# A change to a kernel

A Trainium2 kernel in raw Bass. Each change is traced through the code before it is run; then its result is given, and at the end why.

## The inputs

From the reference program:

~~~python
kernel_name = 'mk_decoder_preln_d1_seqx_r4_f271b1'
~~~

The reference program's inputs, by name, type and shape:

~~~text
x: float32 [4, 512, 512]
ctx_2048: float32 [4, 512, 512]
mask_Bx1xS2_ff0: float32 [4, 1, 512]
L0_attn_Wq: float32 [2048, 512]
L0_attn_Wk: float32 [512, 512]
L0_attn_Wv: float32 [512, 512]
L0_attn_Wo: float32 [512, 2048]
L0_attn_q_scale: float32 [128]
L0_attn_k_scale: float32 [128]
L0_ffn_Wg: float32 [512, 8]
L0_ffn_W1: float32 [8, 512, 704]
L0_ffn_W3: float32 [8, 512, 704]
L0_ffn_W2: float32 [8, 704, 512]
L0_ffn_sw1: float32 [512, 704]
L0_ffn_sw3: float32 [512, 704]
L0_ffn_sw2: float32 [704, 512]
~~~

## The kernel

This version passes the check below. Parts that the changes do not touch are left out, as marked.

~~~python
from contextlib import ExitStack
import concourse.bass as bass
from concourse import mybir
P = 128
B, T, D = 4, 512, 512
NH, NKV, HD = 16, 4, 128
REP = NH // NKV
KC = D // P
TB = T // P
NT = B * TB
UNITS = NKV * B
LN_EPS = 1e-5
# ... lines 13 to 20 left out
NE, H = 8, 704
CAP = B * T // NE
CAP_T = CAP // P
NOBODY = 2 * B * T
HC = H // P
HT = H - HC * P
W13 = 2 * H
NS = HC + 1
# ... lines 29 to 35 left out
RMAX = bass.bass_isa.ReduceOp.max
P_OFF = [P * (j * (j + 1) // 2) for j in range(TB + 1)]
PT_OFF = {0: 0, 1: 512, 3: 896, 2: 1024}
CHUNKS = {"A": (0, 512, [0]), "B": (512, 512, [1, 3]), "C": (1024, 256, [2])}
TILES = ["q0", "v", "q1", "q2", "k", "q3", "o0", "o1", "o2", "o3"]
QKV_TILES, O_TILES = TILES[:6], TILES[6:]
PREP_START = [("q0", 5), ("v", 6)]
PREP_IN_SLOT = [[("q1", 6)], [("q2", 6), ("k", 7)], [("q3", 7)], []]
RING = 2
IN_RING = 8
EARLY_TILES = 4
FIRST_STAGE = IN_RING
class Banks:
    def __init__(self, uses, base, filled, freed):
        self.filled, self.freed = filled, freed
        self.at, seen = {}, {}
        for name, bank in uses:
# ... lines 53 to 55 left out
    def use(self, name):
        bank, n = self.at[name]
        return bank, self.base[bank] + n
def count(uses, of=range(8)):
    return {b: sum(1 for _, bank in uses if bank == b) for b in of}
def unit_uses(prep, final):
    uses = [(f"w_{t}", bank) for t, bank in PREP_START] if prep else []
    for h in range(REP):
        uses += [(f"Q{h}", 7), (f"A{h}", 4), (f"B{h}", 5), (f"C{h}", 6)]
        uses += [("V", 7)] if h == 0 else [("K", 6)] if h == 2 else []
        uses += [(f"w_{t}", bank) for t, bank in PREP_IN_SLOT[h]] if prep else []
        uses += [(f"PV{h}", 4), (f"SS{h}", 5)]
    uses += [("VT", 6), ("O0", 7), ("O1", 4), ("RK", 5), ("O2", 6), ("O3", 4)]
    if prep:
        uses += [(f"w_{t}", 4 + i % 4) for i, t in enumerate(O_TILES)]
    if final:
        uses = [u for u in uses if u[0][0] in "ABCPO"]
    return uses
def shared_uses(ahead):
# ... lines 75 to 81 stand in the diff
    uses += [("ab", 2), ("D0", 6), ("D1", 7), ("D2", 0)]
    uses += [(f"XT{t}", (4, 5, 3, 2)[t]) for t in range(TB if ahead else CAP_T)]
    return uses + [("D3", 1)]
def expert_uses(ahead):
    uses = []
    for c in range(HC):
        uses += [(f"a{c}", 2 * (c % 2)), (f"b{c}", 2 * (c % 2) + 1)]
    uses += [("ab", 2)]
    uses += [(f"XT{t}", 4 + t) for t in range(CAP_T)] if ahead else []
    return uses + [("D0", 6), ("D1", 7)]
def before_shared_uses():
    uses = []
    for t in range(TB):
        uses += [(f"QT{t}", 6 + t % 2), (f"XA{t}", 5)]
    return uses + [(f"XT{t}", t) for t in range(TB)]
def first_uses():
    w = [(f"w_{t}", 4 + i % 4) for i, t in enumerate(TILES)]
    tokens = [[(f"x{b}{t}", 4 + t) for t in range(TB)] for b in range(B)]
    uses = w[:EARLY_TILES] + tokens[0] + w[EARLY_TILES:] + [("V", 6), ("K", 7)]
    for h in range(REP):
        uses += [(f"Q{h}", 4 + h % 2)] + ([(f"SS{h - 1}", 6)] if h else [])
    uses += [(f"SS{REP - 1}", 6), ("VT", 7)] + tokens[1] + [("RK", 6)]
    return uses + tokens[2] + tokens[3]
def decoder(nc, x, ctx_in_dram, mask_dram, Wq, Wk, Wv, Wo, q_scale, k_scale, Wg, W1, W3, W2, sw1, sw3, sw2, out):
    nc_stack = ExitStack()
    with nc_stack as stack:
        def sem(name):
            return stack.enter_context(nc.semaphore(name))
# ... lines 110 to 113 left out
        def sb(name, shape, dtype):
            n = 1
            for s in shape[1:]:
                n *= s
            size = n * (2 if dtype == BF16 else 4)
            t = nc.alloc_sbuf_tensor_at(name, shape, dtype, offset=place[0])
            place[0] += size + (-size) % 32
            assert place[0] <= base + room, (name, place[0] - base - room)
            return t
        psum = [stack.enter_context(nc.psum_tensor(f"bank{i}", [P, 512], F32)) for i in range(8)]
        xres = sb("xres", [P, NT, D], F32)
        ident = sb("ident", [P, P], F32)
# ... lines 126 to 132 left out
        mean = sb("mean", [P, NT], F32)
        rstd = sb("rstd", [P, NT], F32)
        chain_v = sb("chain_v", [P, 20], F32)
        chain_t = sb("chain_t", [P, 20], F32)
        shift = nc.alloc_sbuf_tensor_at("shift", [P, NT], F32, offset=place[0])
        rowmax = sb("rowmax", [P, NT], F32)
        rowmin = sb("rowmin", [P, NT], F32)
        amax = sb("amax", [P, 4], F32)
        ctx_part = sb("ctx_part", [P, B * KC // 2], F32)
        extremes = sb("extremes", [P, 2], F32)
        f8scale = sb("f8scale", [P, 4], F32)
        common_end = place[0]
        xTh = sb("xTh", [P, KC, B * T], F32R)
        xTl = sb("xTl", [P, KC, B * T], F32R)
# ... lines 147 to 152 left out
        qTh = sb("qTh", [P, REP, T], F32R)
        qTl = sb("qTl", [P, REP, T], F32R)
        kTh = sb("kTh", [P, T], F32R)
        kTl = sb("kTl", [P, T], F32R)
# ... lines 157 to 159 left out
        oTh = sb("oTh", [P, REP, T], F32R)
        oTl = sb("oTl", [P, REP, T], F32R)
# ... lines 162 to 165 left out
        qsq = sb("qsq", [P, T], F32)
        ctx_m = nc.alloc_sbuf_tensor_at("ctx_m", [P, D // 2], F32, offset=place[0])
        ctx_q = nc.alloc_sbuf_tensor_at("ctx_q", [P, D], BF16, offset=place[0] + D // 2 * 4)
        ksq = sb("ksq", [P, T], F32)
        kraw = sb("kraw", [P, T], F32)
        vraw = sb("vraw", [P, T], F32)
# ... lines 172 to 179 left out
        first_stats = nc.alloc_sbuf_tensor_at("first_stats", [P, NT, 6], F32, offset=place[0])
        first_mv = nc.alloc_sbuf_tensor_at("first_mv", [P, NT, 2], F32, offset=place[0] + NT * 6 * 4)
# ... lines 182 to 184 left out
        w13h = sb("w13h", [P, KC * W13], F32R)
        w13l = sb("w13l", [P, KC * W13], F32R)
        w13st = sb("w13st", [P, KC * W13], F32)
        w2st = sb("w2st", [P, 2, D], F32)
        assert place[0] <= wstage_at
        w2h = sb("w2h", [P, NS, D], F32R)
        w2l = sb("w2l", [P, NS, D], F32R)
        xh = sb("xh", [P, KC, T], F32R)
        xl = sb("xl", [P, KC, T], F32R)
        hh = sb("hh", [P, NS, T], F32R)
        hl = sb("hl", [P, HC, T], F32R)
        gate_act = sb("gate_act", [P, 2, T], F32)
        hid = sb("hid", [P, 2, T], F32)
        x3n = sb("x3n", [P, TB, D], F32)
        ctxq = sb("ctxq", [P, KC, D], BF16)
# ... lines 200 to 206 stand in the diff
        wg = sb("wg", [P, KC, NE], F32)
        wgh = sb("wgh", [P, KC, NE], F32R)
        wgl = sb("wgl", [P, KC, NE], F32R)
# ... lines 210 to 215 stand in the diff
        onehot = sb("onehot", [P, TB, NE], BF16)
        pos = sb("pos", [P, TB, NE], F32)
        carry = sb("carry", [P, NE], F32)
        r_max = sb("r_max", [P, TB], F32)
        r_idx = sb("r_idx", [P, TB], F32)
        r_sum = sb("r_sum", [P, TB], F32)
        r_sel = sb("r_sel", [P, TB], F32)
# ... lines 223 to 233 left out
        ctxq_dram = nc.dram_tensor("ctxq_dram", [B * T, D], BF16, kind="Internal").ap()
        sent = nc.dram_tensor("sent", [NE * CAP, D], F32, kind="Internal").ap()
        sent_meta = nc.dram_tensor("sent_meta", [NE * CAP, 2], F32, kind="Internal").ap()
        x_shared = nc.dram_tensor("x_shared", [B * T, D], F32, kind="Internal").ap()
# ... lines 238 to 241 left out
        freed = {b: sem(f"freed{b}") for b in range(4, 8)}
# ... lines 243 to 246 left out
        mean_done = sem("mean_done")
# ... lines 248 to 270 left out
        w13_in = [sem(f"w13_in{c}") for c in range(NS)]
# ... lines 272 to 274 left out
        w2_high = sem("w2_high")
        w2_low = sem("w2_low")
        ctxq_in = sem("ctxq_in")
        mask_in = sem("mask_in")
        wg_in = sem("wg_in")
        wg_high = sem("wg_high")
        wg_low = sem("wg_low")
# ... lines 282 to 287 stand in the diff
        xh_done = sem("xh_done")
        act_done = sem("act_done")
        hh_done = sem("hh_done")
        hl_done = sem("hl_done")
        logits_less_max = sem("logits_less_max")
        logits_exp = sem("logits_exp")
# ... lines 294 to 309 left out
        def banks(u, g, prep, final=False):
            return Banks(PREP if prep else FINAL if final else UNIT,
                         {b: n_first[b] + u * n_unit[b] + g * n_prep[b] for b in range(8)}, filled, freed)
        first = Banks(FIRST, {b: 0 for b in range(8)}, filled, freed)
        BEFORE, SHARED, SHARED_LAST = before_shared_uses(), shared_uses(True), shared_uses(False)
        EXPERT, EXPERT_LAST = expert_uses(True), expert_uses(False)
        n_before, n_shared, n_shared_last, n_expert = (count(u) for u in (BEFORE, SHARED, SHARED_LAST, EXPERT))
        before = Banks(BEFORE, {b: 0 for b in range(8)}, mfull, mfree)
        def shared_banks(b, ahead):
            return Banks(SHARED if ahead else SHARED_LAST,
                         {k: n_before[k] + b * n_shared[k] for k in range(8)}, mfull, mfree)
        def expert_banks(e, ahead):
            start = {k: n_before[k] + (B - 1) * n_shared[k] + n_shared_last[k] for k in range(8)}
# ... lines 323 to 334 left out
        def high_parts(prep, final):
            names = [f"w_{t}" for t, _ in PREP_START] if prep else []
            for h in range(REP):
                probabilities = [f"A{h}", f"B{h}", f"C{h}"]
# ... lines 339 to 373 left out
        def _(sp):
# ... lines 375 to 378 left out
            def load_x(b):
                sp.dma_start(xres[:, b * TB:(b + 1) * TB, :], x_tiles[b]).then_inc(x_in[b], 16)
# ... lines 381 to 412 left out
            def load_w13(w1, w3, c, wait):
                if wait is not None:
# ... lines 415 to 420 left out
            def load_w2(w2_rows, c, wait):
                if wait is not None:
# ... lines 423 to 445 left out
            sp.wait_ge(ctxq_out, 16 * B * KC)
# ... lines 447 to 452 left out
            def store_batch(b):
                bank, n = shared_banks(b, True).use(f"D{TB - 1}")
                sp.wait_ge(mfree[bank], n + 1)
                for dst in (out_rows, x_shared):
                    sp.dma_start(dst[bass.ds(b * T, T), :].rearrange("(t p) d -> p t d", p=P),
                                 xres[:, bass.ds(b * TB, TB), :]).then_inc(x_stored, 16)
# ... lines 459 to 472 left out
            sp.wait_ge(tokens_sent, NT * 16)
            load_tokens(0)
            sp.wait_ge(meta_sent, NT * 16)
# ... lines 476 to 489 left out
        def _(pool):
            nc.gpsimd.memset(ident[:], 0.0).then_inc(pool_step, 1)
# ... lines 492 to 500 left out
            nc.gpsimd.tensor_copy(ident_b[:], ident[:]).then_inc(consts, 1)
# ... lines 502 to 512 left out
            def ctx_tile_out(i):
                pool.wait_ge(ctxq_done, i + 1)
                pool.dma_start(ctxq_dram[bass.ds(i * P, P), :], ctx_q[:, :]).then_inc(ctxq_out, 16)
# ... lines 516 to 519 left out
            pool.dma_start(sent_meta.rearrange("(p s) c -> p (s c)", p=P), zeros[:, 0:2 * NT]).then_inc(meta_zeroed, 16)
            pool.dma_start(ctx_stage[:, :], ctx_rows[0:P, :]).then_inc(ctx_in, 16)
            with pool.Fori(0, UNITS - 1) as i:
                ctx_tile_out(i)
                pool.dma_start(ctx_stage[:, :], ctx_rows[bass.ds((i + 1) * P, P), :]).then_inc(ctx_in, 16)
# ... lines 525 to 568 left out
        def _(pe):
            mm = nc.tensor.matmul
            def begin(bk, name):
                bank, n = bk.use(name)
                pe.wait_ge(bk.freed[bank], n)
                return psum[bank]
            def end(bk, name, instruction):
                instruction.then_inc(bk.filled[bk.use(name)[0]], 1)
            def landed(bk, name):
                bank, n = bk.use(name)
                pe.wait_ge(bk.freed[bank], n + 1)
            def product(dst, pairs, n=None):
                last = None
                total = 3 * len(pairs)
                i = 0
                for (lh, ll), (rh, rl) in pairs:
                    for a, b_ in ((lh, rh), (ll, rh), (lh, rl)):
                        last = mm(dst, a, b_, start=(i == 0), stop=(i == total - 1))
                        i += 1
                return last
            def weight_tile(bk, g, t, own_place=False):
# ... lines 590 to 593 left out
                else:
                    place, src = w_place(i)
                    n_before = (g - 1) * (IN_RING // RING) + i // RING if i < IN_RING else g
                    pe.wait_ge(w_in[place], (n_before + 1) * 16)
# ... lines 598 to 610 left out
            def scores(u, h, first_ever=False):
                for j in range(TB):
# ... lines 613 to 617 left out
                    mm(psum[j][:, j * P:n], ident_b[:], causal[:], start=False, stop=False,
                       skip_group_check=True)
# ... lines 620 to 680 left out
            def unit(u, g, b, b_next, prep, final):
# ... lines 682 to 685 left out
                for h in range(REP):
# ... lines 687 to 691 left out
                    for c in "ABC":
                        start, _, keys = CHUNKS[c]
                        ps = begin(bk, f"{c}{h}")
                        for s in keys:
                            for t in range(s, TB):
                                col = PT_OFF[s] - start + (t - s) * P
                                src = P_OFF[t] + s * P
                                last = nc.tensor.transpose(ps[:, col:col + P], probs[:, src:src + P], ident[:])
                        end(bk, f"{c}{h}", last)
# ... lines 701 to 710 left out
                    ps = begin(bk, f"PV{h}")
                    steps = 0
                    for s, c in ((0, "A"), (1, "B"), (3, "B"), (2, "C")):
                        landed(bk, f"{c}{h}")
                        n = (TB - s) * P
                        cols = slice(PT_OFF[s], PT_OFF[s] + n)
                        for a, p_ in ((vh, pTh), (vl, pTh), (vh, pTl)):
                            last = mm(ps[:, s * P:T], a[:, s, :], p_[:, cols], start=(steps == 0),
                                      stop=(steps == 11), skip_group_check=True)
                            steps += 1
                    end(bk, f"PV{h}", last)
# ... lines 722 to 725 left out
                for m in range(TB):
# ... lines 727 to 729 left out
                    if m == 3 and not final:
                        landed(bk, "VT")
                        pe.wait_ge(k_ready, u + 2)
                        scores(u + 1, 0)
                    ps = begin(bk, f"O{m}")
                    if m == 0:
                        landed(bk, f"PV{REP - 1}")
                    last = product(ps[:, :], [
                        ((oTh[:, h, m * P:(m + 1) * P], oTl[:, h, m * P:(m + 1) * P]),
                         (woTh[:, h, :], woTl[:, h, :])) for h in range(REP)])
                    end(bk, f"O{m}", last)
# ... lines 741 to 744 left out
            def token_quantised_blocks(bk, t, n):
                pe.wait_ge(quantised, n + 1)
                ps = begin(bk, f"QT{t}").bitcast(BF16)
                for k in range(KC):
                    last = nc.tensor.transpose(ps[:, k * P:(k + 1) * P], tokens_q[:, t % 2, k * P:(k + 1) * P],
                                               ident_b[:])
                end(bk, f"QT{t}", last)
            def cross_attention(bk, t, b):
                landed(bk, f"QT{t}")
                pe.wait_ge(ctxq_in, 16 * (b + 1))
                ps = begin(bk, f"XA{t}")
                for k in range(KC):
                    last = mm(ps[:, :], tokens_qT[:, t % 2, k, :], ctxq[:, k, :], start=(k == 0), stop=(k == KC - 1))
                end(bk, f"XA{t}", last)
            def token_blocks(bk, t):
                ps = begin(bk, f"XT{t}")
                for k in range(KC):
                    last = nc.tensor.transpose(ps[:, k * P:(k + 1) * P], x3n[:, t, k * P:(k + 1) * P], ident[:])
# ... lines 763 to 775 stand in the diff
                oh = onehot[:, :, :].rearrange("p t e -> p (t e)")
                n = TB * NE
                mm(ps[:, 0:n], tri[:], oh[:, 0:n], start=True, stop=False, skip_group_check=True)
                for s in range(1, TB):
                    mm(ps[:, s * NE:n], ones_b[:], oh[:, 0:n - s * NE], start=False, stop=False,
                       skip_group_check=True)
                for t in range(TB):
                    last = mm(ps[:, n:n + NE], ones_b[:], oh[:, t * NE:(t + 1) * NE], start=False,
                              stop=(t == TB - 1), skip_group_check=True)
                end(bk, "CS", last)
            def hidden_products(bk, n_tok, n_set, between):
                def part(name, c, cols):
                    ps = begin(bk, name)
                    pe.wait_ge(w13_low, n_set * NS + c + 1)
                    high, low = w13_chunk(w13h, c), w13_chunk(w13l, c)
                    steps = 0
                    for k in range(KC):
                        for w, x_ in ((high, xh), (low, xh), (high, xl)):
                            last = mm(ps[:, 0:n_tok], w[:, k, cols], x_[:, k, 0:n_tok],
                                      start=(steps == 0), stop=(steps == 3 * KC - 1))
                            steps += 1
                    end(bk, name, last)
# ... lines 798 to 802 left out
            def down(bk, m, n_set, n_body):
                ps = begin(bk, f"D{m}")
                rows = slice(m * P, (m + 1) * P)
                for c in range(HC):
                    if m == 0:
                        pe.wait_ge(w2_low, n_set * NS + c + 1)
                        pe.wait_ge(hl_done, n_body * NS + c + 1)
                    for i, (a, w) in enumerate(((hh, w2h), (hl, w2h), (hh, w2l))):
                        mm(ps[:, :], a[:, c, rows], w[:, c, :], start=(c + i == 0), stop=False)
                if m == 0:
                    pe.wait_ge(w2_low, (n_set + 1) * NS)
                    pe.wait_ge(hl_done, n_body * NS + NS)
                mm(ps[:, :], hh[:, HC, rows], w2h[:, HC, :], start=False, stop=False)
                end(bk, f"D{m}", mm(ps[:, :], hh[:, HC, rows], w2l[:, HC, :], start=False, stop=True))
# ... lines 817 to 822 left out
            for t in range(TB):
                landed(before, f"XT{t}")
            pe.wait_ge(wg_low, 1)
            pe.wait_ge(route_consts, 5)
            def shared(b, ahead):
                bk = shared_banks(b, ahead)
                def between(c):
# ... lines 830 to 835 stand in the diff
                            token_quantised_blocks(bk, c, (b + 1) * TB + c)
                        if c:
                            cross_attention(bk, c - 1, b + 1)
                hidden_products(bk, T, 0, between)
                down(bk, 0, 0, b)
                down(bk, 1, 0, b)
# ... lines 842 to 849 left out
                for t in range(TB if ahead else CAP_T):
                    landed(bk, f"XT{t}")
# ... lines 852 to 854 left out
            def expert(e, ahead):
# ... lines 856 to 863 left out
                if ahead:
                    for t in range(CAP_T):
                        landed(bk, f"XT{t}")
# ... lines 867 to 870 left out
        def _(act):
            A = nc.scalar.activation
            def full(bk, name):
                bank, n = bk.use(name)
                act.wait_ge(bk.filled[bank], n + 1)
                return psum[bank]
            def high(dst, src):
                A(dst, src, ACT.Copy).then_inc(hi_done, 1)
            def weight_tile(bk, t):
                full(bk, f"w_{t}")
                high(w_dst(t, True), blocks(bk.use(f"w_{t}")[0]))
            def query_head(bk, h, ready_ss):
                ps = full(bk, f"Q{h}")
                high(qTh[:, h, :], ps[:, :])
                ready_ss()
                A(qsq[:], ps[:, :], ACT.Square).then_inc(sq_done, 1)
            def keep(bk, name, dst, sq=None):
                ps = full(bk, name)
                bank = bk.use(name)[0]
                last = A(dst[:], ps[:, :], ACT.Copy)
                if sq is not None:
                    last = A(sq[:], ps[:, :], ACT.Square)
                last.then_inc(bk.freed[bank], 1)
            def normed_keys_high(bk):
                bank, n = bk.use("RK")
                act.wait_ge(bk.freed[bank], n + 1)
                high(kTh[:], kraw[:])
            def w13_high_part(c, n):
                act.wait_ge(w13_in[c], 32 * (n + 1))
                A(w13_chunk(w13h, c), w13_chunk(w13st, c), ACT.Copy).then_inc(w13_high, 1)
            def softmax_exp(u, h):
                for j in range(TB):
# ... lines 903 to 905 left out
                    A(probs[:, P_OFF[j]:P_OFF[j + 1]], psum[j][:, 0:(j + 1) * P], ACT.Exp,
                      bias=nbias[:, c:c + 1], scale=sc[:, c:c + 1],
                      accum_out=rowsum[:, c:c + 1]).then_inc(exp_done, 1)
            def normalise(b, t):
                i = b * TB + t
                act.wait_ge(mean_done, b + 1)
                if i >= 2:
                    full(first, f"x{(i - 2) // TB}{(i - 2) % TB}")
                A(xn[:, i % 2, :], xres[:, i, :], ACT.Identity, bias=shift[:, i:i + 1],
                  scale=rstd[:, i:i + 1]).then_inc(xn_done, 1)
            def ctx_magnitudes(i):
                act.wait_ge(ctx_all_in[i % 4], 16 * (i // 4 + 1))
                A(ctx_all[:, i % 4, :, :], ctx_all[:, i % 4, :, :], ACT.Abs).then_inc(ctx_abs, 1)
            for name, bank in FIRST:
                if name[0] == "w":
                    weight_tile(first, name[2:])
                elif name[0] == "x":
# ... lines 923 to 929 left out
                    full(first, name)
# ... lines 931 to 937 left out
                elif name[0] == "Q":
                    h = int(name[1])
                    query_head(first, h, lambda: full(first, f"SS{h - 1}") if h else None)
                    ctx_magnitudes(h)
                elif name == "VT":
                    full(first, "VT")
# ... lines 944 to 946 left out
            act.wait_ge(ctx_read, B * KC // 2)
            def unit(u, g, b, b_next, prep, final):
# ... lines 949 to 952 left out
                for h in range(REP):
                    if h == 0 and not final:
                        query_head(bk, 0, lambda: None)
                    for c in "ABC":
                        start, n, _ = CHUNKS[c]
                        ps = full(bk, f"{c}{h}")
# ... lines 959 to 961 left out
                    if not final:
                        if h:
                            query_head(bk, h, lambda: full(bk, f"SS{h - 1}"))
# ... lines 965 to 972 left out
                    ps = full(bk, f"PV{h}")
# ... lines 974 to 977 left out
                if not final:
                    full(bk, "VT")
                    high(vh[:, :, :], blocks(bk.use("VT")[0]))
                    normed_keys_high(bk)
                    softmax_exp(u + 1, 0)
                if prep:
                    for t in O_TILES:
                        weight_tile(bk, t)
            units(act, unit)
# ... lines 987 to 992 stand in the diff
                    .then_inc(bk.freed[bk.use(f"QT{t}")[0]], 1)
            def tokens_high(bk, t):
                full(bk, f"XT{t}")
                A(xh[:, :, t * P:(t + 1) * P], blocks(bk.use(f"XT{t}")[0]), ACT.Copy).then_inc(xh_done, 1)
            def router_exp(b):
                act.wait_ge(logits_less_max, b + 1)
                A(le[:, :, :], lt[:, :, :], ACT.Exp).then_inc(logits_exp, 1)
            def hidden_act(bk, c, n_tok):
                name, rows = (f"a{c}", P) if c < HC else ("ab", HT)
                ps = full(bk, name)
                last = A(gate_act[0:rows, c % 2, 0:n_tok], ps[0:rows, 0:n_tok], ACT.Silu)
                last.then_inc(bk.freed[bk.use(name)[0]] if c < HC else act_done, 1)
            def hidden_high(bk, c, n_tok):
                rows = P if c < HC else HT
                bank, n = bk.use(f"b{c}" if c < HC else "ab")
# ... lines 1008 to 1030 stand in the diff
                if ahead:
                    for t in range(TB):
                        tokens_high(bk, t)
                else:
                    w13_high_part(HC, 1)
                    for t in range(CAP_T):
                        tokens_high(bk, t)
# ... lines 1038 to 1040 left out
            def expert(e, ahead):
                bk = expert_banks(e, ahead)
                for c in range(NS):
                    hidden_act(bk, c, CAP)
                    w2_high_part(c, e + 1)
# ... lines 1046 to 1056 left out
        def _(dve):
            V = nc.vector
            def full(bk, name):
                bank, n = bk.use(name)
                dve.wait_ge(bk.filled[bank], n + 1)
                return psum[bank]
            def low(bk, name, dst, src, hi_src, hi_count):
                dve.wait_ge(hi_done, hi_count)
                V.tensor_tensor(dst, src, hi_src.bitcast(F32), ALU.subtract)\
                    .then_inc(bk.freed[bk.use(name)[0]], 1)
# ... lines 1067 to 1069 left out
            def flat(ap):
                return ap.rearrange("p a d -> p (a d)")
            def inverse_root(y, n, src, scale, eps):
                v, t = chain_v[:, 0:n], chain_t[:, 0:n]
                V.tensor_scalar(v, src, scale, eps, ALU.mult, ALU.add)
# ... lines 1075 to 1077 left out
                V.tensor_scalar(y.bitcast(I32), y.bitcast(I32), -1.0, float(0x5F3759DF), ALU.mult, ALU.add)
                for _ in range(3):
                    dve.drain()
                    V.tensor_tensor(t, v, y, ALU.mult)
                    dve.drain()
                    V.tensor_tensor(t, t, y, ALU.mult)
                    dve.drain()
                    V.tensor_scalar(t, t, -0.5, 1.5, ALU.mult, ALU.add)
                    dve.drain()
                    last = V.tensor_tensor(y, y, t, ALU.mult)
                dve.drain()
                return last
            def tile_stats(tile, t, stats=stats):
                V.bn_stats(stats[:, t, :], flat(xres[:, bass.ds(tile, 1), :]))
            def finish_norm(t0, n=TB, stats=stats, mv=mv):
                dve.drain()
                for t in range(n):
                    V.bn_aggr(mv[:, t, :], stats[:, t, :])
                dve.drain()
                V.tensor_copy(mean[:, bass.ds(t0, n)], flat(mv[:, 0:n, 0:1]))
                inverse_root(rstd[:, bass.ds(t0, n)], n, flat(mv[:, 0:n, 1:2]), 1.0, LN_EPS)
            def layer_norm_rows(t0):
                for t in range(TB):
                    tile_stats(t0 + t, t)
                finish_norm(t0)
# ... lines 1103 to 1105 left out
            def take_sums(bk, h):
                ps = full(bk, f"SS{h}")
                V.tensor_copy(ss[:, 4 * h:4 * h + (8 if h == REP - 1 else 4)],
                              ps[:, 0:8 if h == REP - 1 else 4]).then_inc(bk.freed[bk.use(f"SS{h}")[0]], 1)
            def key_norms():
                dve.drain()
                inverse_root(sc[:, :], 20, ss[:, :], 1.0 / HD, QK_EPS)
                V.tensor_scalar(sc[:, 0:16], sc[:, 0:16], SCALE, None, ALU.mult).then_inc(norms_done, 1)
            def normed_keys(bk):
                ps = full(bk, "RK")
                V.scalar_tensor_tensor(out=kraw[:], in0=kraw[:], scalar=qk_scale[:, 0:1], in1=ps[:, :],
                                       op0=ALU.mult, op1=ALU.mult).then_inc(bk.freed[bk.use("RK")[0]], 1)
            def keys_low(bk, n):
                dve.wait_ge(hi_done, n)
                V.tensor_tensor(kTl[:], kraw[:], kTh[:].bitcast(F32), ALU.subtract).then_inc(k_ready, 1)
            def softmax_max(u, h):
                for j in range(TB):
# ... lines 1123 to 1125 left out
                    if j % 2:
                        dve.drain()
                        V.scalar_tensor_tensor(out=nbias[:, c - 1:c + 1], in0=mx[:, c - 1:c + 1], scalar=-1.0,
                                               in1=sc[:, c - 1:c + 1], op0=ALU.mult, op1=ALU.mult)\
                            .then_inc(bias_done, 1)
            def softmax_norm(u, h):
# ... lines 1132 to 1134 left out
                for j in range(TB):
                    cols = slice(P_OFF[j], P_OFF[j + 1])
                    last = V.tensor_scalar(probs[:, cols], probs[:, cols], rinv[:, j:j + 1], None, ALU.mult)
                last.then_inc(norm_done, 1)
            dve.wait_ge(scales_in, 32)
            V.tensor_tensor(qk_scale[:], qs_col[:, 0:1], qs_col[:, 1:2], ALU.mult)
            def x_low(b, t):
                cols = slice((b * TB + t) * P, (b * TB + t + 1) * P)
# ... lines 1143 to 1152 stand in the diff
            for i, t in enumerate(TILES):
                if i == EARLY_TILES:
                    for n in range(TB):
                        x_low(0, n)
                weight_low(first, t, HI_FIRST[f"w_{t}"] + 1)
            for h in range(REP):
                query_low(first, h, HI_FIRST[f"Q{h}"] + 1, h + 1)
                if h:
                    take_sums(first, h - 1)
                if h < B - 1:
                    dve.wait_ge(x_in[h + 1], 16)
                    for t in range(TB):
                        tile_stats((h + 1) * TB + t, h * TB + t, first_stats)
            finish_norm(TB, NT - TB, first_stats, first_mv)
            shift_of(TB, NT - TB)
# ... lines 1168 to 1182 left out
            V.tensor_reduce(amax[:, 0:1], ctx_part[:, 0:B * KC // 2], AX.X, ALU.max).then_inc(ctx_amax, 1)
            def largest_magnitude(most, least, dst):
# ... lines 1185 to 1188 left out
                return V.scalar_tensor_tensor(out=dst, in0=extremes[:, 1:2], scalar=-1.0, in1=extremes[:, 0:1],
                                              op0=ALU.mult, op1=ALU.max)
            def scale_from(src, dst):
# ... lines 1192 to 1195 left out
                V.tensor_scalar(dst, dst, FP8_MAX, None, ALU.mult)
                dve.drain()
            dve.wait_ge(ctx_amax_all, 1)
            scale_from(amax[:, 1:2], f8scale[:, 0:1])
            def to_fp8(y, m, scale, dst):
                V.tensor_scalar(y, y, scale, FP8_MAX, ALU.mult, ALU.min)
                dve.drain()
                V.tensor_scalar(m.bitcast(I32), y.bitcast(I32), EXPONENT, None, ALU.bitwise_and)
                dve.drain()
                V.tensor_scalar(m, m, FP8_LEAST, ROUND_AT, ALU.max, ALU.mult)
                dve.drain()
                V.scalar_tensor_tensor(out=y, in0=y, scalar=-FP8_MAX, in1=m, op0=ALU.max, op1=ALU.add)
                dve.drain()
                return V.tensor_tensor(dst, y, m, ALU.subtract)
            def quantise_ctx(u, half):
# ... lines 1211 to 1213 left out
                last = to_fp8(ctx_stage[:, cols], ctx_m[:], f8scale[:, 0:1], ctx_q[:, cols])
# ... lines 1215 to 1220 left out
            def w13_low_part(c, n):
                dve.wait_ge(w13_high, n * NS + c + 1)
                V.tensor_tensor(w13_chunk(w13l, c), w13_chunk(w13st, c), w13_chunk(w13h, c).bitcast(F32),
                                ALU.subtract).then_inc(w13_low, 1)
            def unit(u, g, b, b_next, prep, final):
# ... lines 1226 to 1233 left out
                for h in range(REP):
# ... lines 1235 to 1256 left out
                    if final and h >= 2:
                        for t in (2 * h - 4, 2 * h - 3):
                            tile_stats((b - 1) * TB + t, t, first_stats)
# ... lines 1260 to 1265 left out
                def add(m, signal=None):
                    ps = full(bk, f"O{m}")
                    row = xres[:, bass.ds(b * TB + m, 1), :].rearrange("p a d -> p (a d)")
                    V.tensor_tensor(row, row, ps[:, :], ALU.add).then_inc(signal or bk.freed[bk.use(f"O{m}")[0]], 1)
                if final:
                    for m in range(TB):
# ... lines 1272 to 1274 left out
                        tile_stats(b * TB + m, TB + m, first_stats)
# ... lines 1276 to 1284 left out
                if previous_norm:
                    layer_norm_rows((b - 1) * TB)
                if prep:
                    for t in O_TILES:
                        weight_low(bk, t, hi(f"w_{t}"))
            units(dve, unit)
            finish_norm((B - 2) * TB, 2 * TB, first_stats, first_mv)
            for e in (rowmax, rowmin):
                V.tensor_tensor(e[:], e[:], mean[:], ALU.subtract)
            dve.drain()
# ... lines 1295 to 1300 stand in the diff
            V.tensor_scalar(f8scale[:, 2:3], amax[:, 3:4], FP8_EPS, 1.0 / FP8_MAX, ALU.max, ALU.mult)
            dve.drain()
# ... lines 1303 to 1313 stand in the diff
                dve.wait_ge(mask_read, b * TB + t)
                dve.wait_ge(mask_in, 16 * (b + 1))
                V.scalar_tensor_tensor(out=attended[:], in0=ps[:, :], scalar=f8scale[:, 2:3], in1=mask_b[:],
                                       op0=ALU.mult, op1=ALU.add).then_inc(bk.freed[bk.use(f"XA{t}")[0]], 1)
# ... lines 1318 to 1326 stand in the diff
                for t in range(TB):
                    tile = b * TB + t
                    V.tensor_scalar(x3n[:, t, :], flat(xres[:, bass.ds(tile, 1), :]),
                                    mean[:, bass.ds(tile, 1)], rstd[:, bass.ds(tile, 1)],
                                    ALU.subtract, ALU.mult).then_inc(x3n_done, 1)
            def tokens_low(bk, t, n):
                dve.wait_ge(xh_done, n)
                name = f"XT{t}"
                cols = slice(t * P, (t + 1) * P)
                V.tensor_tensor(xl[:, :, cols], blocks(bk.use(name)[0]), xh[:, :, cols].bitcast(F32),
                                ALU.subtract).then_inc(bk.freed[bk.use(name)[0]], 1)
            def over_experts(ap):
                return ap.rearrange("p (t a) -> p t a", a=1).to_broadcast([P, TB, NE])
# ... lines 1340 to 1348 stand in the diff
                V.tensor_tensor(lt[:], lg[:], over_experts(r_max[:]), ALU.subtract).then_inc(logits_less_max, 1)
                dve.drain()
                V.tensor_scalar(pos[:], lt[:], 0.0, float(NE), ALU.is_lt, ALU.mult)
                dve.drain()
                V.tensor_tensor(pos[:], pos[:], over_tiles(expert_id[:]), ALU.add)
                dve.drain()
                V.tensor_reduce(r_idx[:], pos[:], AX.X, ALU.min)
                dve.drain()
                V.tensor_tensor(onehot[:], over_tiles(expert_id[:]), over_experts(r_idx[:]), ALU.is_equal)\
                    .then_inc(onehot_done, 1)
                dve.wait_ge(logits_exp, b + 1)
                V.tensor_reduce(r_sum[:], le[:], AX.X, ALU.add)
                dve.drain()
                V.reciprocal(meta[:, :, 1:2].rearrange("p t a -> p (t a)"), r_sum[:])
                V.tensor_copy(meta[:, :, 0:1].rearrange("p t a -> p (t a)"), token_code[:])
                dve.drain()
                V.tensor_scalar(token_code[:], token_code[:], float(T), None, ALU.subtract)
            def place_tokens(bk, b):
                ps = full(bk, "CS")
# ... lines 1368 to 1371 left out
                V.tensor_tensor(carry[:], ps[:, n:n + NE], carry[:], ALU.add)\
                    .then_inc(bk.freed[bk.use("CS")[0]], 1)
                dve.drain()
                V.tensor_tensor(pos[:], pos[:], onehot[:], ALU.mult)
                dve.drain()
                V.tensor_reduce(r_sel[:], pos[:], AX.X, ALU.add)
                V.tensor_scalar(r_t[:], r_idx[:], float(CAP), -1.0, ALU.mult, ALU.add)
# ... lines 1379 to 1383 left out
                V.tensor_scalar(r_sum[:], r_t[:], away, None, ALU.subtract)
                dve.drain()
                V.tensor_tensor(r_sum[:], r_sum[:], r_keep[:], ALU.mult)
# ... lines 1387 to 1389 left out
            def w2_low_part(c, n):
                dve.wait_ge(w2_high, n * NS + c + 1)
                V.tensor_tensor(w2l[:, c, :], w2st[:, c % 2, :], w2h[:, c, :].bitcast(F32), ALU.subtract)\
                    .then_inc(w2_low, 1)
            def hidden(bk, c, n_tok, n_body):
                if c < HC:
                    ps = full(bk, f"b{c}")
                    bank, n = bk.use(f"a{c}")
                    dve.wait_ge(bk.freed[bank], n + 1)
                    V.tensor_tensor(hid[:, c % 2, 0:n_tok], gate_act[:, c % 2, 0:n_tok], ps[:, 0:n_tok], ALU.mult)\
                        .then_inc(bk.freed[bk.use(f"b{c}")[0]], 1)
                    dve.wait_ge(hh_done, n_body * NS + c + 1)
                    V.tensor_tensor(hl[:, c, 0:n_tok], hid[:, c % 2, 0:n_tok], hh[:, c, 0:n_tok].bitcast(F32),
                                    ALU.subtract).then_inc(hl_done, 1)
                else:
                    ps = full(bk, "ab")
                    dve.wait_ge(act_done, n_body + 1)
                    V.tensor_tensor(hid[0:HT, c % 2, 0:n_tok], gate_act[0:HT, c % 2, 0:n_tok], ps[HT:P, 0:n_tok],
                                    ALU.mult).then_inc(bk.freed[bk.use("ab")[0]], 1)
                    dve.wait_ge(hh_done, n_body * NS + c + 1)
                    V.tensor_tensor(hh[HT:P, c, 0:n_tok], hid[0:HT, c % 2, 0:n_tok],
                                    hh[0:HT, c, 0:n_tok].bitcast(F32), ALU.subtract).then_inc(hl_done, 1)
            def add_shared(bk, tile, m):
                ps = full(bk, f"D{m}")
                row = flat(xres[:, bass.ds(tile, 1), :])
                V.tensor_tensor(row, row, ps[:, :], ALU.add).then_inc(bk.freed[bk.use(f"D{m}")[0]], 1)
            for t in range(TB):
# ... lines 1417 to 1433 stand in the diff
                next_tile = (b + 1) * TB
                for c in range(NS):
                    if ahead and c < TB:
                        if c >= 2:
                            full(bk, f"QT{c - 2}")
                        quantise_tokens(next_tile + c, c)
# ... lines 1440 to 1446 stand in the diff
                    if ahead and 1 <= c <= TB:
                        add_cross_attention(bk, next_tile + c - 1, c - 1, b + 1)
                if ahead:
                    normalise_batch(b + 1)
                add_shared(bk, b * TB, 0)
                add_shared(bk, b * TB + 1, 1)
                if not ahead:
# ... lines 1454 to 1462 left out
            V.tensor_scalar(slot_token[:], flat(slot_meta[:, :, 0:1]), -1.0, float(NOBODY), ALU.mult, ALU.add)
            dve.drain()
            V.tensor_scalar(row_from[:], slot_token[:], float(B * T - 1), None, ALU.min)
            V.tensor_scalar(row_to[:], slot_token[:], 0.0, None, ALU.add).then_inc(rows_known, 1)
            def answer(bk, e, m, first):
                ps = full(bk, f"D{m}")
# ... lines 1469 to 1471 left out
                V.scalar_tensor_tensor(out=expert_out[:, m, :], in0=ps[:, :],
                                       scalar=flat(slot_meta[:, bass.ds(e * CAP_T + m, 1), 1:2]),
                                       in1=slot_x[:, m, :], op0=ALU.mult, op1=ALU.add)\
                    .then_inc(bk.freed[bk.use(f"D{m}")[0]], 1)
            def expert(e, ahead, first=False):
                bk = expert_banks(e, ahead)
                for c in range(NS):
                    hidden(bk, c, CAP, B + e)
                    w2_low_part(c, e + 1)
                    if ahead and c:
                        w13_low_part(c - 1, e + 2)
                if ahead:
                    w13_low_part(HC, e + 2)
                    for t in range(CAP_T):
                        tokens_low(bk, t, NT + e * CAP_T + CAP_T + t + 1)
# ... lines 1487 to 1495 left out
_OUTS = [((B, T, D), 'float32')]
def kernel(**inputs):
# ... lines 1498 to 1507 left out
    for i, (shape, dtype) in enumerate(_OUTS):
# ... lines 1509 to 1514 left out
~~~

## The check

Each version is built for the chip and then run in the instruction-level simulator with its race detector on. The run must end, and the outputs must be finite and agree with the reference within bounds. A version can fail by a data race, a semaphore race, a deadlock, NaN or inf, wrong values, a read of memory that it has not written, or a refusal by the build. The simulator fills memory that was never written with NaN and refuses most reads of bytes that still belong to an earlier tile.

## Change 1, to the kernel above

~~~diff
--- before.py
+++ after.py
@@ -75,7 +75,7 @@
     uses = []
     for c in range(HC):
         uses += [(f"a{c}", 2 * (c % 2)), (f"b{c}", 2 * (c % 2) + 1)]
-        uses += [("RT", 6)] if c == 0 else [("CS", 7)] if c == 1 else []
+        uses += [("RT", 6)] if c == 0 else [("LT", 7)] if c == 1 else [("CS", 7)] if c == 2 else []
         if ahead:
             uses += [(f"QT{c}", 4)] if c < TB else []
             uses += [(f"XA{c - 1}", 5)] if c else []
@@ -200,7 +200,7 @@
         tokens_q = sb("tokens_q", [P, 2, D], BF16)
         tokens_qT = sb("tokens_qT", [P, 2, KC, P], BF16)
         q_at = place[0]
-        q_y = sb("q_y", [P, D], F32)
+        q_y = sb("q_y", [P, 2, D], F32)
         q_m = sb("q_m", [P, D], F32)
         attended = sb("attended", [P, D], F32)
         mask_b = sb("mask_b", [P, D], F32)
@@ -210,6 +210,7 @@
         tri = sb("tri", [P, P], BF16)
         ones_b = sb("ones_b", [P, P], BF16)
         expert_id = sb("expert_id", [P, NE], F32)
+        lgT = sb("lgT", [NE, T], F32)
         lg = sb("lg", [P, TB, NE], F32)
         lt = sb("lt", [P, TB, NE], F32)
         le = sb("le", [P, TB, NE], F32)
@@ -282,6 +283,8 @@
         mask_read = sem("mask_read")
         mfull = {b: sem(f"mfull{b}") for b in range(8)}
         mfree = {b: sem(f"mfree{b}") for b in range(8)}
+        y_done = sem("y_done")
+        shifts_done = sem("shifts_done")
         quantised = sem("quantised")
         qT_done = sem("qT_done")
         x3n_done = sem("x3n_done")
@@ -763,13 +766,15 @@
                 end(bk, f"XT{t}", last)
             def router(bk):
                 ps = begin(bk, "RT")
+                end(bk, "RT", product(ps[0:NE, :], [
+                    ((wgh[:, k, :], wgl[:, k, :]), (xh[:, k, :], xl[:, k, :])) for k in range(KC)]))
+            def logit_blocks(bk):
+                landed(bk, "RT")
+                ps = begin(bk, "LT")
                 for t in range(TB):
-                    for k in range(KC):
-                        for i, (a, w) in enumerate(((xh, wgh), (xl, wgh), (xh, wgl))):
-                            last = mm(ps[:, t * NE:(t + 1) * NE], a[:, k, t * P:(t + 1) * P], w[:, k, :],
-                                      start=(t + k + i == 0), stop=(k == KC - 1 and i == 2),
-                                      skip_group_check=True)
-                end(bk, "RT", last)
+                    last = nc.tensor.transpose(ps[:, t * NE:(t + 1) * NE], lgT[:, t * P:(t + 1) * P],
+                                               ident[0:NE, 0:NE])
+                end(bk, "LT", last)
             def count_tokens(bk, b):
                 pe.wait_ge(onehot_done, b + 1)
                 ps = begin(bk, "CS")
@@ -830,6 +835,8 @@
                     if c == 0:
                         router(bk)
                     if c == 1:
+                        logit_blocks(bk)
+                    if c == 2:
                         count_tokens(bk, b)
                     if ahead:
                         if c < TB:
@@ -987,6 +994,15 @@
             def w2_high_part(c, n):
                 act.wait_ge(w2_in[c % 2], 32 * (n * (NS // 2) + c // 2 + 1))
                 A(w2h[:, c, :], w2st[:, c % 2, :], ACT.Copy).then_inc(w2_high, 1)
+            def normalise_tokens(tile, t, n_before):
+                act.wait_ge(shifts_done, 1)
+                if n_before is not None:
+                    act.wait_ge(quantised, n_before)
+                A(q_y[:, t % 2, :], xres[:, bass.ds(tile, 1), :].rearrange("p a d -> p (a d)"), ACT.Identity,
+                  bias=shift[:, bass.ds(tile, 1)], scale=rstd[:, bass.ds(tile, 1)]).then_inc(y_done, 1)
+            def logits_out(bk):
+                ps = full(bk, "RT")
+                A(lgT[:, :], ps[0:NE, :], ACT.Copy).then_inc(bk.freed[bk.use("RT")[0]], 1)
             def quantised_blocks(bk, t):
                 ps = full(bk, f"QT{t}").bitcast(BF16)
                 A(tokens_qT[:, t % 2, :, :], ps[:, 0:D].rearrange("p (k n) -> p k n", k=KC), ACT.Copy)\
@@ -1008,23 +1024,35 @@
                 act.wait_ge(bk.freed[bank], n + 1)
                 A(hh[0:rows, c, 0:n_tok], hid[0:rows, c % 2, 0:n_tok], ACT.Copy).then_inc(hh_done, 1)
             act.wait_ge(attn_done, 1)
+            for c in range(2):
+                w2_high_part(c, 0)
+            for t in range(2):
+                normalise_tokens(t, t, None)
             for t in range(TB):
-                w2_high_part(t, 0)
                 quantised_blocks(before, t)
+                if t + 2 < TB:
+                    normalise_tokens(t + 2, t + 2, t + 1)
             act.wait_ge(wg_in, 16)
             A(wgh[:, :, :], wg[:, :, :], ACT.Copy).then_inc(wg_high, 1)
             for t in range(TB):
                 tokens_high(before, t)
-            for c in range(TB, NS):
-                w2_high_part(c, 0)
+                w2_high_part(2 + t, 0)
             def shared(b, ahead):
                 bk = shared_banks(b, ahead)
+                n_x = (b + 1) * TB
+                if ahead:
+                    for t in range(2):
+                        normalise_tokens(n_x + t, t, n_x + t - 1)
                 for c in range(NS):
                     hidden_act(bk, c, T)
                     if ahead and c < TB:
                         quantised_blocks(bk, c)
                     hidden_high(bk, c, T)
+                    if ahead and c + 2 < TB:
+                        normalise_tokens(n_x + c + 2, c + 2, n_x + c + 1)
                     if c == 0:
+                        logits_out(bk)
+                    if c == 1:
                         router_exp(b)
                     if not ahead and c:
                         w13_high_part(c - 1, 1)
@@ -1143,10 +1171,10 @@
                 name = f"x{b}{t}"
                 low(first, name, xTl[:, :, cols], blocks(first.use(name)[0]), xTh[:, :, cols],
                     HI_FIRST[name] + 1)
-            def shift_of(t0, n):
+            def shift_of(t0, n, done=None):
                 V.scalar_tensor_tensor(out=shift[:, t0:t0 + n], in0=mean[:, t0:t0 + n], scalar=-1.0,
                                        in1=rstd[:, t0:t0 + n], op0=ALU.mult, op1=ALU.mult)\
-                    .then_inc(mean_done, n // TB)
+                    .then_inc(done or mean_done, 1 if done else n // TB)
             dve.wait_ge(x_in[0], 16)
             layer_norm_rows(0)
             shift_of(0, TB)
@@ -1295,6 +1323,7 @@
             for e in (rowmax, rowmin):
                 V.tensor_tensor(e[:], e[:], rstd[:], ALU.mult)
             largest_magnitude(rowmax[:], rowmin[:], amax[:, 2:3]).then_inc(x_amax, 1)
+            shift_of(0, NT, shifts_done)
             dve.wait_ge(x_amax_all, 1)
             scale_from(amax[:, 3:4], f8scale[:, 1:2])
             V.tensor_scalar(f8scale[:, 3:4], amax[:, 1:2], FP8_EPS, 1.0 / FP8_MAX, ALU.max, ALU.mult)
@@ -1303,11 +1332,8 @@
             V.tensor_tensor(f8scale[:, 2:3], f8scale[:, 2:3], f8scale[:, 3:4], ALU.mult)
             dve.drain()
             def quantise_tokens(tile, t):
-                V.tensor_scalar(q_y[:], flat(xres[:, bass.ds(tile, 1), :]),
-                                mean[:, bass.ds(tile, 1)], rstd[:, bass.ds(tile, 1)],
-                                ALU.subtract, ALU.mult)
-                dve.drain()
-                to_fp8(q_y[:], q_m[:], f8scale[:, 1:2], tokens_q[:, t % 2, :]).then_inc(quantised, 1)
+                dve.wait_ge(y_done, tile + 1)
+                to_fp8(q_y[:, t % 2, :], q_m[:], f8scale[:, 1:2], tokens_q[:, t % 2, :]).then_inc(quantised, 1)
                 dve.drain()
             def add_cross_attention(bk, tile, t, b):
                 ps = full(bk, f"XA{t}")
@@ -1318,9 +1344,10 @@
                 dve.drain()
                 row = flat(xres[:, bass.ds(tile, 1), :])
                 V.tensor_tensor(row, row, attended[:], ALU.add).then_inc(mask_read, 1)
+                dve.drain()
+                tile_stats(tile, t)
             def normalise_batch(b, first_batch=False):
-                dve.drain()
-                layer_norm_rows(b * TB)
+                finish_norm(b * TB)
                 if not first_batch:
                     dve.wait_ge(tokens_sent, 16 * TB * b)
                     dve.wait_ge(meta_sent, 16 * TB * b)
@@ -1340,9 +1367,9 @@
             def over_tiles(ap):
                 return ap.rearrange("p (a e) -> p a e", a=1).to_broadcast([P, TB, NE])
             def choose_expert(bk, b):
-                ps = full(bk, "RT")
+                ps = full(bk, "LT")
                 V.tensor_copy(lg[:].rearrange("p t e -> p (t e)"), ps[:, 0:TB * NE])\
-                    .then_inc(bk.freed[bk.use("RT")[0]], 1)
+                    .then_inc(bk.freed[bk.use("LT")[0]], 1)
                 dve.drain()
                 V.tensor_reduce(r_max[:], lg[:], AX.X, ALU.max)
                 dve.drain()
@@ -1417,17 +1444,17 @@
                 if t >= 2:
                     full(before, f"QT{t - 2}")
                 quantise_tokens(t, t)
-                w2_low_part(t, 0)
                 if t:
                     add_cross_attention(before, t - 1, t - 1, 0)
             add_cross_attention(before, TB - 1, TB - 1, 0)
             normalise_batch(0, True)
+            for c in range(2):
+                w2_low_part(c, 0)
             dve.wait_ge(wg_high, 1)
             V.tensor_tensor(wgl[:, :, :], wg[:, :, :], wgh[:, :, :].bitcast(F32), ALU.subtract).then_inc(wg_low, 1)
             for t in range(TB):
                 tokens_low(before, t, t + 1)
-            for c in range(TB, NS):
-                w2_low_part(c, 0)
+                w2_low_part(2 + t, 0)
             dve.wait_ge(route_consts, 5)
             def shared(b, ahead):
                 bk = shared_banks(b, ahead)
@@ -1440,7 +1467,7 @@
                     hidden(bk, c, T, b)
                     if not ahead and c:
                         w13_low_part(c - 1, 1)
-                    if c == 0:
+                    if c == 1:
                         choose_expert(bk, b)
                     if c == 3:
                         place_tokens(bk, b)
~~~

### Trace

1. The diff, hunk by hunk.
- `shared_uses`: bank 7 gets `LT` at c=1 and `CS` moves to c=2; `RT` stays on bank 6.
- `q_y` grows to [P,2,D] (+2048 B); `lgT` [NE,T] F32 is new (+2048 B).
- New semaphores `y_done` and `shifts_done`.
- PE: `router` writes `ps[0:NE,:]`; `logit_blocks` transposes `lgT` into `LT`; `between` runs it at c=1 and `count_tokens` at c=2.
- ACT: `normalise_tokens` and `logits_out` are new; `w2_high_part` is reordered; `router_exp` moves from c=0 to c=1.
- DVE: `shift_of` takes `done`, plus a call over all NT; `quantise_tokens` waits on `y_done`; `tile_stats` moves into `add_cross_attention`; `choose_expert` reads `LT` and moves to c=1; `w2_low_part` is reordered.

2. Bank counts. With NS=6 and HC=5, bank 6 has `RT, D0` and bank 7 has `LT, CS, D1`. `count` derives the bases from the same list. Each use has one free: `RT` by ACT in `logits_out`, `LT` by DVE in `choose_expert`, `CS` by DVE in `place_tokens`. `D0` begins only after `RT` is freed, so ACT's and DVE's increments of `mfree[6]` are separated by PE's wait. The ledger balances.

3. Router shapes. The stationary `wgh[:, k, :]` is [128,8] and the moving `xh[:, k, :]` is [128,512], giving [8,512], exactly one bank of fp32. The 12 products start once. `lgT[:, t*P:(t+1)*P]` is [8,128] with identity [8,8], giving [128,8] at columns 8t. ACT writes all of `lgT` before `landed(bk, "RT")` passes. The next batch's write follows the next `RT` fill and a `router_exp` that depended on `LT`, so the old transposes are over.

4. Does `shift` clobber live data? It shares its offset with `rowmax`. The new `shift_of(0, NT, shifts_done)` comes after `largest_magnitude(rowmax[:], ...)`, whose last instruction reads `extremes`; the reducing lines are left out. The printed text has no later reader of `rowmax`. `mean` and `rstd` were finished before a `dve.drain()`. ACT reads tile columns only after `shifts_done >= 1`.

5. `q_y` slots. Before the loop, tiles 0 and 1 fill slots 0 and 1; tile 2 needs `quantised >= 1`, tile 3 needs 2. In shared(0), n_x=4: tile 4 waits 3 (tile 2 finished with slot 0), tile 5 waits 4, tile 6 waits 5, tile 7 waits 6. DVE waits `y_done >= tile + 1`. It rewrites `xres` in the cross attention only after that wait, and `rstd` for the batch later still. No overlap appears.

6. Moved statistics. `add_cross_attention` writes the row, drains, and then calls `tile_stats(tile, t)` for t=0..3; `finish_norm` drains first. All four slots are written before `bn_aggr`.

7. Space. The two growths total 4096 B, while `room`, `base` and several allocations are left out, so the total cannot be formed. The printed `assert` guards it, but nothing printed shows it tripping.

8. The w2 order before shared(0). DVE now does `w2_low_part(0,0)` after `normalise_batch(0, True)`. Whether SP queues the third w2 load ahead of the mask load is in left-out lines; no finding. Afterwards ACT's `tokens_high(t)`, `w2_high_part(2+t)` and DVE's `tokens_low(t)`, `w2_low_part(2+t)` run in matching order.

9. shared(b) with `ahead` true, c=0 and 1. ACT at c=0 ends with `logits_out`. PE at c=1 does `LT` and QT1. DVE does `hidden(1)`, then `choose_expert`, which sends `logits_less_max`. ACT does `hidden_high(1)`, `normalise_tokens`, `router_exp`. DVE's inner wait `logits_exp >= b+1` is then met. At c=2, `count_tokens` finds `onehot_done`. `w13_low_part` is not in this path, so batches 0 to 2 proceed.

10. shared(3) with `ahead` false, c=1: do the moved router steps still meet the w13 conversion in the same order on both engines?
ACT after `hidden_high(bk, 1, T)`:
`if c == 1: router_exp(b)`, then `if not ahead and c: w13_high_part(c - 1, 1)`.
DVE after `hidden(bk, 1, T, b)`:
`if not ahead and c: w13_low_part(c - 1, 1)`, then `if c == 1: choose_expert(bk, b)`.
The orders are opposite.

11. Numbers for step 10. `w13_low_part(0, 1)` waits `w13_high >= 1*6 + 0 + 1 = 7`. Set 0 has NS=6 chunks, giving 6. The seventh increment is ACT's `w13_high_part(0, 1)`, queued behind `router_exp(3)`. That waits `logits_less_max >= 4`; batches 0..2 gave 3, and the fourth is in `choose_expert(bk, 3)`, queued behind DVE's wait for 7. At c=0 in this batch `not ahead and c` is false, so no earlier chunk of set 1 is converted. The only printed increment of `w13_high` is in `w13_high_part`, whose other calls for this set (c=2 onward and `w13_high_part(HC, 1)`) come later on ACT. Each engine waits for an instruction behind the other's wait.

12. Could an engine slip past? The waits are in the sequencers' program order, and the Trainium skill gives ScalarE and VectorE as strict FIFO queues. Before the change `choose_expert` and `router_exp` were at c=0, where neither engine had w13 work, so the opposite order of the branches did no harm.

13. Weighing. The slot reuse, the shift alias and the bank counts hold up on the printed lines; the hidden SP order and the space total stay open without evidence of a fault. The cycle at shared(3), c=1 is certain on every schedule. The forecast is that three batches pass through the shared stage, after which ACT and DVE stop for ever, and PE behind them.

Verdict before the run: it deadlocks (chance of passing: 2 in 100).

### Result

The version deadlocked.

~~~text
DeadlockException: Deadlock detected!
simulate(): machine quiescent with 19 timeline(s) still parked — deadlock:
  core 0 I-4077: parked on SemWait { wait: SyncWait { sync_type: semaphore, id: 196, ant_name: Some("onehot_done"), wait_mode: sem_ge_imm, wait_value: Some(4), wait_reg: None }, receive_overhead_ns: 12 }
  core 0 I-420: parked on SemWait { wait: SyncWait { sync_type: semaphore, id: 198, ant_name: Some("tokens_sent"), wait_mode: sem_ge_imm, wait_value: Some(256), wait_reg: None }, receive_overhead_ns: 0 }
  core 0 I-5856: parked on SemWait { wait: SyncWait { sync_type: semaphore, id: 194, ant_name: Some("logits_less_max"), wait_mode: sem_ge_imm, wait_value: Some(4), wait_reg: None }, receive_overhead_ns: 8 }
[cut]
~~~

## Trying a fix

Step 11 found this cycle. I-5856 waits for `logits_less_max` 4, the wait of `router_exp(3)`; I-4077's `onehot_done` 4 and I-420's `tokens_sent` 256 follow from it. Moving `choose_expert` to c=1 set it off; placing it before `w13_low_part` restores ACT's order.

~~~diff
--- before.py
+++ after.py
@@ -1466,8 +1466,8 @@
                         quantise_tokens(next_tile + c, c)
                     hidden(bk, c, T, b)
+                    if c == 1:
+                        choose_expert(bk, b)
                     if not ahead and c:
                         w13_low_part(c - 1, 1)
-                    if c == 1:
-                        choose_expert(bk, b)
                     if c == 3:
                         place_tokens(bk, b)
~~~

DVE now raises `logits_less_max` to 4 without `w13_high` 7; ACT runs `router_exp(3)`, which meets `logits_exp` 4, and then `w13_high_part(0, 1)`. The `LT` input needs only `logits_out` and PE. No count or space total changes. The main risk is a fault hidden until now: wrong values from the changed rounding before fp8, or reuse of the grown `q_y` region in the expert stage. Neither shows in the printed lines. Chance of passing: 85 in 100.

The patched version passed the check.

The pass confirms that the reordered exchange completes. It isolates no hunk of the change, and the patched version was not run on a chip. The patch cures the cycle and keeps the change; `w13_low_part(0, 1)` gives up its place before `choose_expert`. Swapping ACT's two branches should break the same cycle, but that was not run, and what SP's load of the chunk waits for is in left-out lines. "needs only `logits_out` and PE" is too narrow: `begin(bk, "LT")` also waits for DVE's earlier frees of bank 7.

## Why change 1 failed

The deciding rule, from the code, is that two engines stop when each waits for an increment queued behind the other's wait. Before the change both router steps ran at c=0, where `not ahead and c` is false, which protected the opposite branch order. A chip would hang too: the skill gives each engine its own instruction stream, and ACT and DVE queues as strict FIFO. Not run on a chip.

The trace in hindsight. The trace's forecast of a deadlock was right. Steps 10 and 11 decided it, and they hold. The printed part of the message shows ACT's wait for `logits_less_max` 4; DVE's wait for `w13_high` 7 is not in it and is read from the code, and the patch that passed removes exactly that wait from in front of `choose_expert`. Recounted: NS = 6; `quantised` waits of 3, 4, 5 and 6 for tiles 4 to 7; 12 router products; growth of 2048 + 2048 = 4096 B. Steps 4, 7 and 8 met left-out lines and said so. The patched version keeps the new buffers, the `shift` reuse and the w2 order, so under this check the doubts about space and about the load order are settled. The run showed no second fault.

To carry over. When a handshake between two engines moves to another loop trip, compare on both engines its order against every other handshake active in that trip, the last trip's special branches included, and count the increments available at each wait.
